# A change to a kernel

A Trainium2 kernel in raw Bass. Each change is traced through the code before it is run; then its result is given, and at the end why.

## The inputs

From the reference program:

~~~python
kernel_name = 'mk_decoder_preln_d2_seqx_r8_99a5a8'
~~~

The reference program's inputs, by name, type and shape:

~~~text
x: float32 [4, 256, 256]
ctx_2048: float32 [4, 256, 256]
itok_BxS_13_99985: int32 [4, 256]
L0_attn_Wqkv: float32 [256, 768]
L0_attn_Wo: float32 [256, 256]
L0_ffn_Wg: float32 [16, 256]
L0_ffn_W1: float32 [16, 176, 256]
L0_ffn_W3: float32 [16, 176, 256]
L0_ffn_W2: float32 [16, 256, 176]
L0_ffn_Ws1: float32 [352, 256]
L0_ffn_Ws3: float32 [352, 256]
L0_ffn_Ws2: float32 [256, 352]
L1_attn_w_qkv: float32 [768, 256]
L1_attn_w_proj: float32 [256, 256]
L1_ffn_w_gate: float32 [1024, 256]
L1_ffn_w_up: float32 [1024, 256]
L1_ffn_w_down: float32 [256, 1024]
L1_ffn_ln_weight: float32 [1024]
~~~

## The kernel

This version passes the check below. Parts that the changes do not touch are left out, as marked.

~~~python
from contextlib import ExitStack
import numpy as np
import concourse.bass as bass
from concourse import mybir
ALU = mybir.AluOpType
ACT = mybir.ActivationFunctionType
AX = mybir.AxisListType
F32 = mybir.dt.float32
F16 = mybir.dt.float16
BF16 = mybir.dt.bfloat16
I32 = mybir.dt.int32
U32 = mybir.dt.uint32
# ... lines 13 to 15 left out
B, S, D = 4, 256, 256
# ... lines 17 to 24 left out
MOE_ROWS = E0 * INTER + SHARED
MOE_TILES = -(-MOE_ROWS // P)
MOE_PAD = MOE_TILES * P
E1, F1 = 4, 256
HASH_TILES = E1 * F1 // P
# ... lines 30 to 71 left out
        self.sem, self.per = sem, per
    def at(self, turn, k):
        return turn * self.per + k
def decoder(nc, x, tok, w0, wg, ctxT, w1, w3, w2, tern, lnw, const, ident16, sel0, sel1, out):
    ctx = ExitStack()
    with ctx:
# ... lines 78 to 216 left out
        ps = ctx.enter_context(nc.psum_tensor("ps", [P, 8, 512], F32))
# ... lines 218 to 231 left out
        d_lnw = sig("d_lnw")
# ... lines 233 to 249 left out
        x_ok = sig("x_ok")
# ... lines 251 to 277 left out
        q_ev = sig("q_ev")
# ... lines 279 to 299 left out
        e_dn = sig("e_dn")
# ... lines 301 to 315 left out
        def head(it):
            b = it % B
            return (b if b < 2 else 3 * b - 3) if it < B else 3 * B + (2 * b - 1 if b else 0)
# ... lines 319 to 329 left out
        def _(sp):
# ... lines 331 to 360 left out
            sp.wait_ge(x_ok.sem, 2 * B + 2)
            sp.dma_start(lnwb[:, :], lnw[None, :].to_broadcast([P, INNER])).then_inc(d_lnw.sem, 16)
# ... lines 363 to 367 left out
        def _(g):
            def rsqrt_ln(ln):
                g.wait_ge(moments.sem, ln + 1)
                g.tensor_tensor(ve[:, :], mv[:, :, 1], half[:, 8:10], ALU.add).then_inc(veps.sem, 1)
                g.wait_ge(veps.sem, ln + 1)
                g.tensor_tensor(rstd[:, :], ve[:, :], half[:, 0:2], ALU.pow).then_inc(rstd_ok.sem, 1)
# ... lines 374 to 384 left out
            g.memset(kst[:, :, :, 48:64], 0.0)
            g.memset(zero16[:, :], 0.0)
            g.memset(mtok[:, :, :, :], 0.0)
            g.memset(ctk[:, :, :], 1.0).then_inc(k_pool.sem, 1)
            g.wait_ge(k_pool.sem, 1)
            for vt in vts:
                g.memset(vt[:, :, :, HD:HD + 1], 1.0).then_inc(k_pool.sem, 1)
            rsqrt_ln(head(0))
            g.wait_ge(c_amax.sem, 1)
            g.partition_all_reduce(cam2[:, :], cam[:, :], P, RMAX).then_inc(c_all.sem, 1)
            g.wait_ge(d_ctx.sem, 16)
            g.tensor_scalar(ch[:, :, :, :], cs[:, :, :, :], 1.0, None, ALU.mult).then_inc(c_hi.sem, 1)
            g.wait_ge(c_hi.sem, 1)
            g.tensor_tensor(cl[:, :, :, :], cs[:, :, :, :], ch[:, :, :, :], ALU.subtract).then_inc(c_lo.sem, 1)
            rsqrt_ln(head(1))
            for b in range(B):
                if b:
                    rsqrt_ln(router(b - 1))
                split_lo(b, 0)
                split_lo(b, 1)
                rsqrt_ln(context(b))
                if b < B - 2:
                    rsqrt_ln(head(b + 2))
                split_lo(b, 2)
            rsqrt_ln(router(B - 1))
            n = 0
            g.wait_ge(abs_ok.sem, B)
            g.wait_ge(cw_ok.sem, B + 1)
            g.partition_all_reduce(aall[:, :], asum[:, :], P, RADD).then_inc(p_step.sem, 1)
            g.wait_ge(p_step.sem, 1)
            g.tensor_tensor(wsc[:, 2:5], aall[:, 2:8:2], aall[:, 3:8:2], ALU.add).then_inc(p_step.sem, 1)
            g.wait_ge(p_step.sem, 2)
            g.tensor_scalar(wms[:, 2:5], wsc[:, 2:5], 1.0 / (INNER * D), 1e-5, ALU.mult, ALU.max)
            g.tensor_scalar(wms[:, 0:1], aall[:, 0:1], 1.0 / (QKV * D), 1e-5, ALU.mult, ALU.max)
            g.tensor_scalar(wms[:, 1:2], aall[:, 1:2], 1.0 / (D * D), 1e-5, ALU.mult, ALU.max).then_inc(p_step.sem, 1)
# ... lines 420 to 425 stand in the diff
                parts = [(0, QKV * KT, 0), (QKV * KT, TERN, 1)] if n == 0 else [(0, TERN, n + 1)]
                w = tstage[:, n % 2, :]
                for a, z, k in parts:
                    g.tensor_scalar(w[:, a:z], w[:, a:z], winv[:, k:k + 1], ROUND, ALU.mult, ALU.add).then_inc(p_step.sem, 1)
                step += len(parts)
                g.wait_ge(p_step.sem, step)
                g.tensor_scalar(w, w, ROUND - 1.0, ROUND + 1.0, ALU.max, ALU.min).then_inc(p_step.sem, 1)
# ... lines 433 to 446 stand in the diff
                    rsqrt_ln(5 * B + b + 1)
                if t >= 2:
                    g.wait_ge(f_q.sem, t - 1)
                for c in range(2):
                    g.wait_ge(f_h.sem, f_h.at(t, c + 1))
                    g.tensor_tensor(fw[:, j, c * 512:(c + 1) * 512], fh[:, j, c * 512:(c + 1) * 512],
                                    lnwb[:, c * 512:(c + 1) * 512], ALU.mult).then_inc(f_w.sem, 1)
                g.wait_ge(f_sq.sem, t + 1)
                g.tensor_tensor(sse[:, j:j + 1], ssq[:, j:j + 1], half[:, 10:11], ALU.add).then_inc(p_step.sem, 1)
                g.wait_ge(p_step.sem, step + t + 1)
                g.tensor_tensor(rms[:, j:j + 1], sse[:, j:j + 1], half[:, 0:1], ALU.pow).then_inc(f_p.sem, 1)
        @block.tensor
        def _(pe):
            def turn32(src, ready, value, bank=7):
                pe.wait_ge(ready, value)
                for kt in range(KT):
                    for j in range(JT):
                        mm = pe.transpose(ps[:, bank, kt * S + j * P:kt * S + (j + 1) * P],
                                          src[:, j, kt * P:(kt + 1) * P], ident)
                mm.then_inc(fT.sem, 1)
            def turn16(turn):
                pe.wait_ge(q_ok.sem, turn + 1)
                for kt in range(KT):
                    for j in range(JT):
                        mm = pe.transpose(bank16(7)[:, kt * S + j * P:kt * S + (j + 1) * P],
                                          qq[:, j, kt * P:(kt + 1) * P], id16[:, :])
                mm.then_inc(q_T.sem, 1)
            def three(out_ap, lh, ll, rh, rl):
                terms = [(lh, rh), (lh, rl), (ll, rh)]
                for n, (a, c) in enumerate(terms):
                    for kt in range(KT):
                        mm = pe.matmul(out_ap, a(kt), c(kt), start=(n == 0 and kt == 0), stop=(n == 2 and kt == KT - 1))
                return mm
            def unit(n):
                first = 8 * (n // 3)
# ... lines 482 to 574 left out
            def first_turn(it):
                if it < B:
                    turn32(y, y_ok.sem, head(it) + 1)
                else:
                    turn16(q_head(it - B))
            def project(it, j):
                if j == 0:
                    pe.wait_ge(f_lo.sem if it < B else q_ev.sem, (head(it) if it < B else q_head(it - B)) + 1)
                else:
                    pe.wait_ge(rope_ok.sem, rope_ok.at(it, 1))
                    pe.wait_ge(v_ok.sem, v_ok.at(it, 1))
                lh = lambda kt: yTh[:, kt, j * P:(j + 1) * P]
                ll = lambda kt: yTl[:, kt, j * P:(j + 1) * P]
                for bank, a, z in ((6, 0, 512), (7, 512, QKV)):
                    if it < B:
                        mm = three(ps[:, bank, 0:z - a], lh, ll, lambda kt: W(w0h, kt, a, z), lambda kt: W(w0l, kt, a, z))
                    else:
                        for kt in range(KT):
                            mm = pe.matmul(ps[:, bank, 0:z - a], lh(kt), wt[:, 0, kt * QKV + a:kt * QKV + z],
                                           start=(kt == 0), stop=(kt == 1))
                mm.then_inc(qkv_ok.sem, 1)
# ... lines 596 to 611 left out
            def phase_a(it, more, router_of=None):
                scores_exp(it, 0)
                if more:
                    if it > B:
                        pe.wait_ge(f_lo.sem, 3 * B + it - B)
                    elif 0 < it < B:
                        pe.wait_ge(x_ok.sem, 2 * it)
                    first_turn(it + 1)
                scores_exp(it, 1)
                if more and it < B:
                    project(it + 1, 0)
# ... lines 623 to 625 left out
                if more and it >= B:
                    project(it + 1, 0)
# ... lines 628 to 635 left out
                if more:
                    project(it + 1, 1)
# ... lines 638 to 657 left out
            def phase_b0(b, more):
# ... lines 659 to 676 left out
                pe.wait_ge(q_ev.sem, b + 1)
# ... lines 678 to 684 left out
            def phase_b1(b, more):
# ... lines 686 to 689 left out
                pe.wait_ge(q_ev.sem, q_output(b) + 1)
# ... lines 691 to 699 left out
            def experts(half_, tiles, first, gate, up, down, sel, weights, sums_read=None, between=()):
                t0 = half_ * 512
# ... lines 702 to 717 left out
                              start=True, stop=True).then_inc(e_c.sem, 1)
                def outer(p, par, done, last):
                    pe.wait_ge(e_lo.sem, done)
                    for j in range(4):
                        for a, c in ((0, 0), (0, 1), (1, 0)):
                            mm = pe.matmul(ps[:, j // 2, (j % 2) * D:(j % 2 + 1) * D],
                                           (hh, hl)[a][:, par, j * P:(j + 1) * P], down(c, p, par),
                                           start=False, stop=last, skip_group_check=True)
                    mm.then_inc(e_dn.sem, 1)
                for par in range(2):
                    products(0, par, first + par - 1 if first else None)
                    if between:
                        between[par]()
                    else:
                        spread(0, par)
                if between:
                    for par in range(2):
                        spread(0, par)
                if sums_read:
                    pe.wait_ge(x_ok.sem, sums_read)
                for k in range(2):
                    pe.matmul(ps[:, k, :], zero16[:, 0:P], zero16[:, :], start=True, stop=False, skip_group_check=True)
                with pe.Fori(1, tiles // 2) as p:
                    for par in range(2):
                        inner(p, par, 2 * p + (first + par - 1))
                        outer(p - 1, par, 2 * p + (first + par - 1), False)
                last = tiles // 2
                if tiles % 2:
                    inner(last, 0, first + tiles - 2)
                for i in range(2 * last - 2, tiles):
                    outer(i // 2, i % 2, first + i + 1, i == tiles - 1)
            pe.wait_ge(d_c.sem, 32)
            W = lambda t, kt, a, z: t[:, kt * QKV + a:kt * QKV + z]
            WO = lambda t, kt: t[:, 1536 + kt * D:1536 + (kt + 1) * D]
            WG = lambda t, kt: t[:, 2048 + kt * E0:2048 + (kt + 1) * E0]
# ... lines 753 to 763 stand in the diff
            pe.wait_ge(k_pool.sem, 3)
            pe.wait_ge(cw_ok.sem, 1)
            for n in range(6):
                scores_max(0, n)
            maxima_turned(0)
            for b in range(B):
                phase_a(b, b < B - 1, b - 1 if b else None)
                phase_b0(b, b < B - 1)
            def last_routed():
                logits(B - 1)
                router_turned(B - 1)
                pe.wait_ge(cw_ok.sem, B + 1)
            pe.wait_ge(wst_lo.sem, 3 * B)
            pe.wait_ge(d_sel0.sem, 16)
            for half_ in range(2):
                experts(half_, MOE_TILES, half_ * MOE_TILES,
                        lambda a, kt, p, par: (wh, wl)[a][0][:, bass.ds(p * 256 + (kt * MOE_PAD + par * P), P)],
                        lambda a, kt, p, par: (wh, wl)[a][1][:, bass.ds(p * 256 + (kt * MOE_PAD + par * P), P)],
                        lambda a, p, par: (wh, wl)[a][2][:, bass.ds(p * 512 + par * D, D)],
                        lambda p, par: sel0s[:, bass.ds(p * 256 + par * P, P)], cT, 2 * B + 1 if half_ else None,
                        () if half_ else (lambda: router_norm_turned(B - 1), last_routed))
            pe.wait_ge(tern_q.sem, 4)
            first_turn(B)
            for j in range(JT):
                project(B, j)
            for u in range(4):
                stack(B, u)
            for n in range(6):
                scores_max(B, n)
            maxima_turned(B)
            for b in range(B):
                phase_a(B + b, b < B - 1)
                phase_b1(b, b < B - 1)
            pe.wait_ge(f_lo.sem, 4 * B)
            cflat = [t[:, :, :, :].rearrange("p e k d -> p (e k d)") for t in (ch, cl)]
            for half_ in range(2):
                experts(half_, HASH_TILES, 2 * MOE_TILES + half_ * HASH_TILES,
                        lambda a, kt, p, par: cflat[a][:, bass.ds(p * 512 + (kt * D + par * P), P)], None,
                        lambda a, p, par: cflat[a][:, bass.ds(p * 512 + par * D, D)],
                        lambda p, par: sel1s[:, bass.ds(p * 256 + par * P, P)], cT1, 3 * B + 3 if half_ else None)
            def gate_up(t):
                b, j = divmod(t, 2)
                pe.wait_ge(q_ev.sem, 3 * B + b + 1)
                for c in range(2):
                    u = 2 * t + c
                    if u >= 3:
                        pe.wait_ge(f_h.sem, u - 2)
                    for w in range(2):
                        for kt in range(KT):
                            mm = pe.matmul(ps[:, 2 * (u % 3) + w, :], fyT[:, b % 2, kt, j * P:(j + 1) * P],
                                           wt[:, 1 + w, kt * INNER + c * 512:kt * INNER + (c + 1) * 512],
                                           start=(kt == 0), stop=(kt == 1))
                        mm.then_inc(f_gu.sem, 1)
            def rounded_turned(b):
                pe.wait_ge(q_ok.sem, 3 * B + b + 1)
                for kt in range(KT):
                    for j in range(JT):
                        mm = pe.transpose(bank16(6)[:, kt * S + j * P:kt * S + (j + 1) * P],
                                          qq[:, j, kt * P:(kt + 1) * P], id16[:, :])
                mm.then_inc(q_T.sem, 1)
# ... lines 824 to 829 stand in the diff
                if t:
                    pe.wait_ge(f_add.sem, t)
                pe.wait_ge(f_ev.sem, t + 1)
                for c in range(8):
# ... lines 834 to 846 stand in the diff
        @block.scalar
        def _(act):
            first_cols = KT * QKV
            def split_hi(turn, dst, bank=7):
                act.wait_ge(fT.sem, turn + 1)
                act.activation(dst, ps[:, bank, :].rearrange("p (k t) -> p k t", k=KT), ACT.Copy).then_inc(f_hi.sem, 1)
            def quantised(turn):
                act.wait_ge(q_T.sem, turn + 1)
                act.activation(yTh[:, :, :], bank16(7)[:, 0:KT * S].rearrange("p (k t) -> p k t", k=KT),
                               ACT.Copy).then_inc(q_ev.sem, 1)
            def stacks(it, j):
                act.wait_ge(rope_ok.sem, rope_ok.at(it, j + 1))
                q = rr[:, j, 0:D].rearrange("p (h c) -> p h c", h=H)
                k = rr[:, j, D:2 * D].rearrange("p (h c) -> p h c", h=H)
                act.activation(vts[it % 2][:, j, :, 0:HD], ps[:, 7, 0:D].rearrange("p (h c) -> p h c", h=H), ACT.Copy,
                               scale=1.0 if it < B else scal[:, j:j + 1]).then_inc(v_ok.sem, 1)
                for slot in range(2):
                    act.activation(qst[:, j, :, slot * HD:(slot + 1) * HD], q, ACT.Copy)
                    last = act.activation(kst[:, j, :, 2 * slot * HD:(2 * slot + 1) * HD], k, ACT.Copy)
                last.then_inc(qk_hi.sem, 1)
            def turned_queries(it, u):
                act.wait_ge(st_T.sem, st_T.at(it, 2 * u + 1))
                act.activation(qTs[it % 2][:, 4 * u:4 * u + 4, :], bank16(6)[:, :].rearrange("p (a t) -> p a t", a=4),
                               ACT.Copy).then_inc(st_a.sem, 1)
            def maxima_high(it):
                act.wait_ge(mx_ok.sem, mx_ok.at(it, 12))
                for j in range(JT):
                    last = act.activation(mtok[:, j, :, 0:H], nmx[:, j, None, :].to_broadcast([P, 2, H]), ACT.Copy)
                last.then_inc(m_hi.sem, 1)
            def maxima_turned(it):
                act.wait_ge(m_T.sem, m_T.at(it, 1))
                act.activation(mT[:, :], bank16(0, BF16)[:, 0:S], ACT.Copy).then_inc(m_ok.sem, 1)
            def exponentials(it, n):
                act.wait_ge(s_exp.sem, s_exp.at(it, n + 1))
                if n > 3:
# ... lines 882 to 886 left out
            def first_turn(it):
                if it < B:
                    split_hi(head(it), yTh[:, :, :])
# ... lines 890 to 904 left out
                act.activation(wh[n][:, b * W_SLICE:(b + 1) * W_SLICE], stage[:, n, :], ACT.Copy).then_inc(wst_hi.sem, 1)
            def phase_a(it, more, router_of=None):
                exponentials(it, 0)
                if more:
                    first_turn(it + 1)
                exponentials(it, 1)
                if router_of is not None:
                    router_hi(router_of)
                exponentials(it, 2)
                if 0 < it < B:
                    slices(it, 0)
                exponentials(it, 3)
                if router_of is not None:
                    router_exp(router_of)
                if more:
                    stacks(it + 1, 0)
                exponentials(it, 4)
                if more:
                    stacks(it + 1, 1)
                exponentials(it, 5)
                if it == 0:
                    slices(it, 0)
                if more:
                    turned_queries(it + 1, 0)
                    turned_queries(it + 1, 1)
                if it < B:
                    slices(it, 1)
                    slices(it, 2)
            def start(it):
                if it == 0:
                    act.wait_ge(d_wqkv.sem, 16)
                    act.activation(w0h[:, 0:first_cols], w0s[:, 0:first_cols], ACT.Copy).then_inc(w0_hi.sem, 1)
                first_turn(it)
                if it == 0:
                    act.wait_ge(d_w0.sem, 32)
# ... lines 940 to 949 stand in the diff
                maxima_turned(it)
            start(0)
            for b in range(B):
                more = b < B - 1
                phase_a(b, more, b - 1 if b else None)
                split_hi(context(b), yTh[:, :, :])
                if b:
                    router_turned(b - 1)
                quantised(b)
                if more:
                    maxima_high(b + 1)
                    maxima_turned(b + 1)
            router_hi(B - 1)
            router_exp(B - 1)
            router_turned(B - 1)
            def magnitudes(n):
                act.wait_ge(d_abs[n % 2].sem, 16 * (n // 2 + 1))
                if n:
                    act.wait_ge(abs_ok.sem, n)
                w = tstage[:, n % 2, :]
                act.activation(absj[:, 0:1536], w[:, 0:1536], ACT.Abs, accum_out=asum[:, 2 * n:2 * n + 1])
                act.activation(absj[:, 1536:TERN], w[:, 1536:TERN], ACT.Abs,
                               accum_out=asum[:, 2 * n + 1:2 * n + 2]).then_inc(abs_ok.sem, 1)
            def tile(n, par, recycled):
                act.wait_ge(e_a.sem, n + 1)
                act.activation(sil[:, par, :], ps[:, 2 + par, :], ACT.Silu).then_inc(e_sil.sem, 1)
                act.wait_ge(e_hc.sem, n + 1)
                if recycled:
                    act.wait_ge(e_dn.sem, n - 1)
                act.activation(hh[:, par, :], hc[:, par, :], ACT.Copy).then_inc(e_hi.sem, 1)
            def experts(tiles, first, parts=()):
                for par in range(2):
                    tile(first + par, par, first > 0)
                    if par < len(parts):
                        magnitudes(parts[par])
                with act.Fori(1, tiles // 2) as p:
                    for par in range(2):
                        tile(2 * p + (first + par), par, True)
                if tiles % 2:
                    tile(first + tiles - 1, 0, True)
                for part in parts[2:]:
                    magnitudes(part)
            experts(MOE_TILES, 0, range(4))
            experts(MOE_TILES, MOE_TILES)
            start(B)
            for b in range(B):
                more = b < B - 1
                phase_a(B + b, more)
                quantised(q_output(b))
                if more:
                    maxima_high(B + b + 1)
                    maxima_turned(B + b + 1)
                split_hi(3 * B + b, yah[:, :, b * S:(b + 1) * S])
            for half_ in range(2):
                experts(HASH_TILES, 2 * MOE_TILES + half_ * HASH_TILES)
            def rounded_turned(b):
                act.wait_ge(q_T.sem, 3 * B + b + 1)
                act.activation(fyT[:, b % 2, :, :], bank16(6)[:, 0:KT * S].rearrange("p (k t) -> p k t", k=KT),
                               ACT.Copy).then_inc(q_ev.sem, 1)
            def silu(t, c):
                b, j = divmod(t, 2)
                u = 2 * t + c
                act.wait_ge(f_gu.sem, f_gu.at(u, 1))
                act.activation(fs[:, j, c * 512:(c + 1) * 512], ps[:, 2 * (u % 3), :], ACT.Silu,
                               scale=gg[:, b % 2, 0, j:j + 1]).then_inc(f_sil.sem, 1)
            def squares(t):
                j = t % 2
                act.wait_ge(f_h.sem, f_h.at(t, 2))
                act.activation(fsq[:, j, :], fh[:, j, :], ACT.Square, scale=float(INNER) ** -0.5,
                               accum_out=ssq[:, j:j + 1]).then_inc(f_sq.sem, 1)
            def down(t):
                act.wait_ge(f_qT.sem, t + 1)
                act.activation(fqT[:, t % 2, :, :], bank16(6)[:, :].rearrange("p (c t) -> p c t", c=8),
                               ACT.Copy).then_inc(f_ev.sem, 1)
            rounded_turned(0)
            silu(0, 0)
# ... lines 1026 to 1038 stand in the diff
        @block.vector
        def _(dve):
            start, count = [0], [0]
            sites = [0]
            def alone():
                dve.tensor_copy(idle[:, sites[0]:sites[0] + 1], cst[:, 0:1])
                sites[0] += 1
            def link(ins):
                count[0] += 1
                ins.then_inc(v_step.sem, 1)
                dve.wait_ge(v_step.sem, start[0] + count[0])
            TT, TS = dve.tensor_tensor, dve.tensor_scalar
            def to_e4m3(out16, src, e, m):
                for part in range(3):
                    link(to_e4m3_part(out16, src, e, m, part))
                return to_e4m3_part(out16, src, e, m, 3)
            def to_e4m3_part(out16, src, e, m, part):
                if part == 0:
                    return TS(e.bitcast(U32), src.bitcast(U32), 0x7F800000, None, ALU.bitwise_and)
                if part == 1:
                    return TS(m, e, FP8_LEAST, FP8_ROUND, ALU.max, ALU.mult)
                if part == 2:
                    return TT(e, src, m, ALU.add)
                return TT(out16, e, m, ALU.subtract)
            def moments_of(ln, b):
                for j in range(JT):
                    last = dve.bn_stats(st[:, j, :], tile_of(b, j))
                last.then_inc(stats.sem, 1)
                dve.wait_ge(stats.sem, ln + 1)
                for j in range(JT):
                    last = dve.bn_aggr(mv[:, j, :], st[:, j, :])
                last.then_inc(moments.sem, 1)
            def normalised(ln, b, dst=y):
                dve.wait_ge(rstd_ok.sem, ln + 1)
                for j in range(JT):
                    last = TS(dst[:, j, :], tile_of(b, j), mv[:, j, 0:1], rstd[:, j:j + 1], ALU.subtract, ALU.mult)
# ... lines 1075 to 1086 left out
            def token_experts():
                dve.wait_ge(d_sel.sem, 32)
                dve.memset(tge[:, :, 0:1], 1.0)
                dve.memset(tge[:, :, E1:E1 + 1], 0.0)
                link(dve.tensor_copy(tkf[:, :], tki[:, :]))
                for e in range(1, E1):
                    last = TS(tge[:, :, e], tkf[:, :], float(e * (VOCAB // E1)), None, ALU.is_ge)
                link(last)
                TT(toh[:, :, :], tge[:, :, 0:E1], tge[:, :, 1:E1 + 1], ALU.subtract).then_inc(t_ok.sem, 1)
# ... lines 1096 to 1149 left out
            def maxima_low(it):
                dve.wait_ge(m_hi.sem, m_hi.at(it, 1))
                for j in range(JT):
                    last = TT(mtok[:, j, :, H:2 * H], nmx[:, j, None, :].to_broadcast([P, 2, H]), mtok[:, j, :, 0:H], ALU.subtract)
                last.then_inc(m_lo.sem, 1)
# ... lines 1155 to 1165 left out
            def first_norm(it):
                normalised(head(it), it % B)
                if it >= B:
                    int8(y, [(scal[:, :], 0)])
            def first_low(it):
                if it < B:
                    split_lo(head(it), yTl[:, :, :], yTh[:, :, :])
# ... lines 1173 to 1229 left out
            def phase_a(it, more, router_of=None):
# ... lines 1231 to 1233 left out
                if routes:
                    moments_of(router(router_of), router_of)
# ... lines 1236 to 1250 left out
                    context_rounded(0)
                    context_rounded(1)
                if routes:
                    router_groups(router_of)
                if more:
                    queries_keys(it + 1, 1)
                    low_parts(it + 1, 0)
                normal(it, 1)
                if more:
                    low_parts(it + 1, 1)
                if it == 0:
                    context_rounded(2)
                if more:
                    turned_keys(it + 1, 0)
                turned(it, 2)
                if more:
                    turned_keys(it + 1, 1)
                if more and it >= B:
                    maximum(it + 1, 0)
                turned(it, 3)
                normal(it, 2)
                if it == 0:
                    context_rounded(3)
                if more and it >= B:
                    maximum(it + 1, 1)
                normal(it, 3)
                if routes:
                    router_experts(router_of)
                dve.wait_ge(o_ok.sem, o_ok.at(it, 4))
            def next_maxima(it, more, ns):
                for n in ns:
                    if more:
                        maximum(it + 1, n)
            def begin(it):
                if it == 0:
                    dve.wait_ge(d_x.sem, 16)
# ... lines 1287 to 1300 stand in the diff
                    low_parts(it, j)
                for u in range(2):
                    turned_keys(it, u)
                maximum(it, 0)
                moments_of(head(it + 1), 1)
                for n in range(1, 6):
                    maximum(it, n)
                maxima_low(it)
                first_norm(it + 1)
            xj = lambda b: xs[:, bass.ds(2 * b, 2), :]
            blocks = lambda t: t[:, :, :, :].rearrange("p e k (n c) -> p (e k n) c", n=2)
            begin(0)
            dve.wait_ge(d_rest.sem, 16)
            def phase_b0(b, more):
                split_lo(context(b), yTl[:, :, :], yTh[:, :, :])
                next_maxima(b, more, (0, 1))
                dve.wait_ge(att_ok.sem, b + 1)
                TT(xj(b), xj(b), ps[:, 6, :].rearrange("p (j d) -> p j d", j=JT), ALU.add).then_inc(x_ok.sem, 1)
                dve.wait_ge(x_ok.sem, 2 * b + 1)
                moments_of(context(b), b)
                next_maxima(b, more, (2,))
                normalised(context(b), b)
                four = lambda t: t[:, :, :].rearrange("p j (k c) -> p (j k) c", k=KT)
                link(dve.tensor_reduce(am[:, 0:4], four(y), AX.X, ALU.max, apply_absolute_value=True))
                link(TS(sf[:, 0:4], am[:, 0:4], 1e-4, None, ALU.max))
                TS(sd[:, 0:4], sf[:, 0:4], 1.0 / FP8_MAX, None, ALU.mult)
                link(dve.reciprocal(ri[:, 0:4], sf[:, 0:4]))
                link(TS(sc[:, 0:4], ri[:, 0:4], FP8_MAX, None, ALU.mult))
                link(TT(four(qf), four(y), sc[:, 0:4, None].to_broadcast([P, 4, P]), ALU.mult))
                to_e4m3(qq[:, :, :].rearrange("p j d -> p (j d)"), qf[:, :, :].rearrange("p j d -> p (j d)"),
                        rA[:, :], rB[:, :]).then_inc(q_ok.sem, 1)
                if b < B - 2:
                    moments_of(head(b + 2), b + 2)
                next_maxima(b, more, (3, 4, 5))
                for j in range(JT):
                    last = TT(cmb[:, j, :, :], sd[:, 2 * j:2 * j + 2, None].to_broadcast([P, KT, 2]), csw[:, b, :, :], ALU.mult)
                link(last)
                if more:
                    maxima_low(b + 1)
                if b < B - 2:
                    first_norm(b + 2)
                dve.wait_ge(xa_ok.sem, b + 1)
                scaled = rr[:, :, :].rearrange("p j (k n c) -> p (j k n) c", k=KT, n=2)
                link(TT(scaled, ps[:, 6:8, :].rearrange("p j (k n c) -> p (j k n) c", k=KT, n=2),
                        cmb[:, :, :, :].rearrange("p j k n -> p (j k n)")[:, :, None].to_broadcast([P, 8, P]), ALU.mult))
                link(TT(xj(b), xj(b), rr[:, :, 0:D], ALU.add))
                TT(xj(b), xj(b), rr[:, :, D:2 * D], ALU.add).then_inc(x_ok.sem, 1)
                dve.wait_ge(x_ok.sem, 2 * b + 2)
            for b in range(B):
                phase_a(b, b < B - 1, b - 1 if b else None)
                phase_b0(b, b < B - 1)
            moments_of(router(B - 1), B - 1)
            normalised(router(B - 1), B - 1, yr)
            router_low(B - 1)
            router_scores(B - 1)
            router_groups(B - 1)
            router_experts(B - 1)
            def tile(n, par, up):
                dve.wait_ge(e_sil.sem, n + 1)
                if up:
                    dve.wait_ge(e_b.sem, n + 1)
                TT(hb[:, par, :], sil[:, par, :], ps[:, (4 if up else 2) + par, :], ALU.mult).then_inc(e_hb.sem, 1)
                dve.wait_ge(e_hb.sem, n + 1)
                dve.wait_ge(e_c.sem, n + 1)
                TT(hc[:, par, :], hb[:, par, :], ps[:, 6 + par, :], ALU.mult).then_inc(e_hc.sem, 1)
                dve.wait_ge(e_hi.sem, n + 1)
                TT(hl[:, par, :], hc[:, par, :], hh[:, par, :], ALU.subtract).then_inc(e_lo.sem, 1)
            def experts(tiles, first, up, half_):
                for par in range(2):
                    tile(first + par, par, up)
                with dve.Fori(1, tiles // 2) as p:
                    for par in range(2):
                        tile(2 * p + (first + par), par, up)
                if tiles % 2:
                    tile(first + tiles - 1, 0, up)
# ... lines 1376 to 1384 stand in the diff
                it, more = b + B, b < B - 1
                phase_a(it, more)
                int8(o, [(scal[:, :], 1)])
                next_maxima(it, more, (2, 3))
                dve.wait_ge(att_ok.sem, it + 1)
                for j in range(JT):
                    last = dve.scalar_tensor_tensor(tile_of(b, j), ps[:, 6, j * D:(j + 1) * D], scal[:, j:j + 1],
                                                    tile_of(b, j), ALU.mult, ALU.add)
                last.then_inc(x_ok.sem, 1)
# ... lines 1394 to 1411 stand in the diff
            def hidden(t):
                b, j = divmod(t, 2)
                for c in range(2):
                    u = 2 * t + c
                    dve.wait_ge(f_gu.sem, f_gu.at(u, 2))
                    dve.wait_ge(f_sil.sem, u + 1)
                    cols = slice(c * 512, (c + 1) * 512)
                    dve.scalar_tensor_tensor(fh[:, j, cols], ps[:, 2 * (u % 3) + 1, :], gg[:, b % 2, 1, j:j + 1],
                                             fs[:, j, cols], ALU.mult, ALU.mult).then_inc(f_h.sem, 1)
            def largest(t):
                j = t % 2
                dve.wait_ge(f_w.sem, f_w.at(t, 2))
                link(dve.tensor_reduce(ga[:, j:j + 1], fw[:, j, :], AX.X, ALU.max, apply_absolute_value=True))
            def rounded(t):
                j = t % 2
                one = slice(j, j + 1)
                dve.wait_ge(f_p.sem, t + 1)
                link(TS(gb[:, one], ga[:, one], rms[:, one], 1e-5, ALU.mult, ALU.max))
                TS(gf[:, one], gb[:, one], wms[:, 4:5], 1.0 / 127.0, ALU.mult, ALU.mult)
                link(dve.reciprocal(gc[:, one], gb[:, one]))
                link(TS(gd[:, one], gc[:, one], 127.0, rms[:, one], ALU.mult, ALU.mult))
                link(TS(ff[:, j, :], fw[:, j, :], gd[:, one], ROUND, ALU.mult, ALU.add))
                TS(fq[:, j, :], ff[:, j, :], -ROUND, 127.0, ALU.add, ALU.min).then_inc(f_q.sem, 1)
            def added(t):
                b, j = divmod(t, 2)
# ... lines 1437 to 1444 stand in the diff
                if more:
                    moments_of(5 * B + b + 1, b + 1)
                hidden(t)
                if t:
                    largest(t - 1)
                if more:
                    rounded_norm(b + 1)
                if t:
                    rounded(t - 1)
                if t >= 2:
                    added(t - 2)
            largest(2 * B - 1)
            rounded(2 * B - 1)
            added(2 * B - 2)
            added(2 * B - 1)
def kernel(x, ctx_2048, itok_BxS_13_99985, L0_attn_Wqkv, L0_attn_Wo, L0_ffn_Wg, L0_ffn_W1, L0_ffn_W3, L0_ffn_W2,
           L0_ffn_Ws1, L0_ffn_Ws3, L0_ffn_Ws2, L1_attn_w_qkv, L1_attn_w_proj, L1_ffn_w_gate, L1_ffn_w_up,
           L1_ffn_w_down, L1_ffn_ln_weight):
    import concourse.bacc as _bacc
    from concourse.bass_utils import run_bass_kernel_spmd as _run
    def rows(w):
        w = np.asarray(w)
        return np.ascontiguousarray(w.reshape(-1, P, w.shape[1]).transpose(1, 0, 2).reshape(P, -1))
    def padded(w):
        w = np.concatenate([np.asarray(a) for a in w])
        return np.concatenate([w, np.zeros((MOE_PAD - MOE_ROWS, w.shape[1]), w.dtype)])
    ctx = np.asarray(ctx_2048)
    w1 = padded([np.asarray(L0_ffn_W1).reshape(E0 * INTER, D), L0_ffn_Ws1])
    w3 = padded([np.asarray(L0_ffn_W3).reshape(E0 * INTER, D), L0_ffn_Ws3])
    w2 = padded([np.asarray(L0_ffn_W2).transpose(0, 2, 1).reshape(E0 * INTER, D), np.asarray(L0_ffn_Ws2).T])
    sel0, sel1 = selections()
    arrays = {
        "x": np.asarray(x),
        "tok": np.ascontiguousarray(np.asarray(itok_BxS_13_99985).reshape(2 * B, P).T),
        "w0": np.concatenate([rows(L0_attn_Wqkv), rows(L0_attn_Wo)], axis=1),
# ... lines 1480 to 1495 left out
~~~

## The check

Each version is built for the chip and then run in the instruction-level simulator with its race detector on. The run must end, and the outputs must be finite and agree with the reference within bounds. A version can fail by a data race, a semaphore race, a deadlock, NaN or inf, wrong values, a read of memory that it has not written, or a refusal by the build. The simulator fills memory that was never written with NaN and refuses most reads of bytes that still belong to an earlier tile. The race detector takes semaphore waits and drains, with what follows from them, as order. Queue order serves between TensorE's matmuls and transposes, except in the row-tile case below; on another engine it does not order a compute instruction's write after an earlier compute instruction's read, whatever the distance. It also counts as data races, when nothing orders them, two engines on one PSUM bank and 32-partition quadrant, reads included; two matmuls from different row tiles of one tiling mode into one bank and quadrant; and two Pool instructions in which different Q7 cores both read or both write the same 16 partitions, the cores being counted from each operand's start partition. A wait on an engine's compute instruction covers its earlier compute instructions. Most reads of SBUF or PSUM bytes last written under another tensor's name are refused, padding included.

## Change 1, to the kernel above

~~~diff
--- before.py
+++ after.py
@@ -420,6 +420,7 @@
             g.wait_ge(p_step.sem, 3)
             g.tensor_tensor(winv[:, :], wms[:, :], half[:, 2:7], ALU.pow).then_inc(p_step.sem, 1)
             g.wait_ge(p_step.sem, 4)
+            rsqrt_ln(head(B))
             step = 4
             for n in range(4):
                 g.wait_ge(d_ts[n % 2].sem, 16 * (n // 2 + 1))
@@ -433,14 +434,13 @@
                 step += 1
                 g.wait_ge(p_step.sem, step)
                 g.tensor_scalar(wt[:, n, :], w, -ROUND, None, ALU.add).then_inc(tern_q.sem, 1)
-            rsqrt_ln(head(B))
             rsqrt_ln(head(B + 1))
             for b in range(B):
                 rsqrt_ln(tail(b))
                 if b < B - 2:
                     rsqrt_ln(head(B + b + 2))
+            rsqrt_ln(5 * B)
             g.wait_ge(d_lnw.sem, 16)
-            rsqrt_ln(5 * B)
             for t in range(2 * B):
                 b, j = divmod(t, 2)
                 if j == 0 and b < B - 1:
@@ -753,11 +753,11 @@
             first_turn(0)
             pe.wait_ge(w0_lo.sem, 1)
             project(0, 0)
+            project(0, 1)
             pe.wait_ge(t_ok.sem, 1)
             for n in range(2 * B):
                 mm = pe.transpose(bank16(5)[0:E1, n * P:(n + 1) * P], toh[:, n, :], id16[:, :])
             mm.then_inc(t_T.sem, 1)
-            project(0, 1)
             for u in range(4):
                 stack(0, u)
             pe.wait_ge(k_dve.sem, 1)
@@ -824,6 +824,7 @@
             def down(t):
                 b, j = divmod(t, 2)
                 pe.wait_ge(f_q.sem, t + 1)
+                pe.wait_ge(q_ev.sem, 3 * B + min((t + 1) // 2 + 2, B))
                 for c in range(8):
                     mm = pe.transpose(bank16(6)[:, c * P:(c + 1) * P], fq[:, j, c * P:(c + 1) * P], id16[:, :])
                 mm.then_inc(f_qT.sem, 1)
@@ -834,13 +835,14 @@
                     mm = pe.matmul(ps[:, 7, 0:D], fqT[:, j, c, :], wt[:, 3, c * D:(c + 1) * D],
                                    start=(c == 0), stop=(c == 7))
                 mm.then_inc(f_dn.sem, 1)
+            pe.wait_ge(x_ok.sem, 3 * B + 4)
             rounded_turned(0)
             gate_up(0)
             for t in range(2 * B):
-                if t % 2 and t < 2 * B - 1:
-                    rounded_turned(t // 2 + 1)
                 if t < 2 * B - 1:
                     gate_up(t + 1)
+                if t % 2 == 0 and t < 2 * B - 2:
+                    rounded_turned(t // 2 + 1)
                 if t:
                     down(t - 1)
             down(2 * B - 1)
@@ -940,10 +942,10 @@
                     act.activation(w0h[:, first_cols:], w0s[:, first_cols:], ACT.Copy).then_inc(w0_hi.sem, 1)
                     act.wait_ge(k_pool.sem, 3)
                 stacks(it, 0)
+                stacks(it, 1)
                 if it == 0:
                     act.wait_ge(t_T.sem, 1)
                     act.activation(cT1[:, :], bank16(5)[0:E1, 0:T], ACT.Copy).then_inc(cw_ok.sem, 1)
-                stacks(it, 1)
                 for u in range(2):
                     turned_queries(it, u)
                 maxima_high(it)
@@ -1026,13 +1028,13 @@
             silu(0, 1)
             for t in range(2 * B):
                 more = t < 2 * B - 1
-                if t % 2 and more:
-                    rounded_turned(t // 2 + 1)
                 if more:
                     silu(t + 1, 0)
                 squares(t)
                 if more:
                     silu(t + 1, 1)
+                if t % 2 == 0 and t < 2 * B - 2:
+                    rounded_turned(t // 2 + 1)
                 if t:
                     down(t - 1)
             down(2 * B - 1)
@@ -1287,14 +1289,11 @@
                     moments_of(0, 0)
                     constants_made()
                     normalised(0, 0)
-                    token_experts()
                     first_weights_low(0)
-                else:
-                    moments_of(head(it), 0)
-                    first_norm(it)
                 first_low(it)
                 queries_keys(it, 0)
                 if it == 0:
+                    token_experts()
                     context_amax()
                 queries_keys(it, 1)
                 for j in range(JT):
@@ -1376,9 +1375,12 @@
                 dve.wait_ge(e_dn.sem, first + tiles)
                 xh = xs[:, 4 * half_:4 * half_ + 4, :].rearrange("p n d -> p (n d)")
                 TT(xh, xh, ps[:, 0:2, :].rearrange("p a c -> p (a c)"), ALU.add).then_inc(x_ok.sem, 1)
-            for half_ in range(2):
-                experts(MOE_TILES, half_ * MOE_TILES, True, half_)
+            experts(MOE_TILES, 0, True, 0)
+            dve.wait_ge(x_ok.sem, 2 * B + 1)
+            moments_of(head(B), 0)
             dve.wait_ge(p_step.sem, 4)
+            first_norm(B)
+            experts(MOE_TILES, MOE_TILES, True, 1)
             dve.wait_ge(x_ok.sem, 2 * B + 2)
             begin(B)
             for b in range(B):
@@ -1394,18 +1396,15 @@
                 next_maxima(it, more, (4, 5))
                 dve.wait_ge(x_ok.sem, b + (2 * B + 3))
                 moments_of(tail(b), b)
+                if more:
+                    maxima_low(it + 1)
                 normalised(tail(b), b, yr)
                 if b < B - 2:
                     moments_of(head(it + 2), b + 2)
-                if more:
-                    maxima_low(it + 1)
                 if b < B - 2:
                     first_norm(it + 2)
                 split_lo(3 * B + b, yal[:, :, b * S:(b + 1) * S], yah[:, :, b * S:(b + 1) * S])
-            for half_ in range(2):
-                experts(HASH_TILES, 2 * MOE_TILES + half_ * HASH_TILES, False, half_)
-            dve.wait_ge(d_lnw.sem, 16)
-            dve.wait_ge(x_ok.sem, 3 * B + 4)
+            experts(HASH_TILES, 2 * MOE_TILES, False, 0)
             def rounded_norm(b):
                 normalised(5 * B + b, b)
                 int8(y, [(gg[:, b % 2, 0, :], 2), (gg[:, b % 2, 1, :], 3)])
@@ -1437,8 +1436,11 @@
                 dve.wait_ge(f_dn.sem, t + 1)
                 dve.scalar_tensor_tensor(tile_of(b, j), ps[:, 7, 0:D], gf[:, j:j + 1], tile_of(b, j),
                                          ALU.mult, ALU.add).then_inc(f_add.sem, 1)
+            dve.wait_ge(x_ok.sem, 3 * B + 3)
             moments_of(5 * B, 0)
             rounded_norm(0)
+            experts(HASH_TILES, 2 * MOE_TILES + HASH_TILES, False, 1)
+            dve.wait_ge(x_ok.sem, 3 * B + 4)
             for t in range(2 * B):
                 b, j = divmod(t, 2)
                 more = j == 0 and b < B - 1
~~~

### Trace

1. Hunks in order.
 - Pool: `rsqrt_ln(head(B))` moves before the ternary loop; `rsqrt_ln(5 * B)` moves before the `d_lnw` wait (moments, veps, rstd_ok, ve, rstd).
 - PE start: `project(0, 1)` moves ahead of the `toh` transposes into bank 5 (banks 5, 6, 7; t_ok, t_T).
 - PE tail: `down` gains a `q_ev` wait, `x_ok` 3B+4 is awaited before `rounded_turned(0)`, and later `rounded_turned` calls move to even t after `gate_up` (bank 6).
 - Act: `stacks(it, 1)` goes before the `cT1` copy; `rounded_turned` moves after the silus.
 - DVE: `token_experts` moves after `queries_keys(0, 0)`; layer 1's first norm moves between the MoE halves; `maxima_low` moves before the tail's `normalised`; `moments_of(5 * B, 0)` and `rounded_norm(0)` move between the hash halves; the `d_lnw` wait goes.

2. Numbers. B=4, so head(0)=0, head(1)=1, head(4)=12, head(5)=13, and the final norms start at 20. x_ok is 8 after `phase_b0`, 9 and 10 after the MoE halves, 14 after `phase_b1`, and 15 and 16 after the hash halves. The new waits 2B+1=9, 3B+3=15 and 3B+4=16 match.

3. Is there a cycle around `rsqrt_ln(12)`? Pool reaches it after p_step 4, which needs `abs_ok` 4 and `cw_ok` 5. Act issues `magnitudes(2)` and `magnitudes(3)` after half 0 and before half 1, so they need nothing from DVE's half 1. Pool then waits for moments 13. DVE gives it after x_ok 9, before its own wait for p_step 4. `first_norm(B)` waits for rstd_ok 13, which Pool gives before any `d_ts` wait. SP's unseen part must already supply `d_abs` before half 1 can end, since Act's half 1 follows the magnitudes. No cycle.

4. Is the data right for that early norm? `moments_of(head(B), 0)` reads batch 0, columns 0:4 of `xs` being batches 0 and 1. They are final after the add that raises x_ok to 9, and half 1 writes only 4:8. `int8` takes the weight scale with index 0; wms is complete at p_step 3. Norm 11 comes from the last router before the experts, so stats and moments still rise in order of ln.

5. Do ve, mv or rstd race? Pool's write of ve for 12 follows moments 13. DVE issues that after norm 11's `normalised`, which waited on rstd_ok 12, the increment of the pow that read ve. The DVE reads of mv and rstd precede the `bn_stats` whose wait covers them. mv is next overwritten in `begin` for 13, after `first_norm(B)` has waited on Pool's rstd. Ordered.

6. Does the early `qq` overwrite something unread? Its previous reader is PE's turn 3, ordered before DVE by `xa_ok` 4. PE reads the new contents in `first_turn(B)`, after both halves. The second norm of the layer writes `qq` only in `begin(B)`, after project and stacks. No fault.

7. Start-up. PE runs `project(0,0)`, `project(0,1)`, then waits on t_ok. `project(0,1)` needs `rope_ok` from `queries_keys(0,0)` and `v_ok` from `stacks(0,0)`. DVE runs `queries_keys(0,0)`, `token_experts`, `context_amax`, `queries_keys(0,1)`; none of the middle ones as printed needs PE. `stacks(0,1)` needs `rope_ok` from the second. Act then waits on t_T, which PE issues right after. No cycle.

8. Bank 5: Act's copy to `cT1` can now overlap `stack(0, u)`. Does stack write bank 5? Its body is left out, but `turned_queries` reads bank 6 as a whole bank per unit, and in steady state stacking runs among the scores. The printed evidence points to 6 and 7. The scores wait on `pe.wait_ge(cw_ok.sem, 1)`, which is Act's increment on that very copy. Before that wait, nothing printed puts another access on bank 5.

9. `token_experts` itself: the memsets and tkf precede a link, whose wait covers them; `link(last)` precedes the `toh` subtract. PE still waits on t_ok. The `d_sel` wait now comes later on DVE; its name and the tki read suggest token and selection data, neither needed by `queries_keys(0,0)` in printed lines.

10. `phase_b1`: `maxima_low(it + 1)` waits on m_hi, which needs mx_ok's twelve parts (six maxima, `next_maxima` up to 5 done) and Act past `quantised(q_output(b))`. That needs PE's turn on `int8(o)`, issued earlier. The tail norm is not upstream. Afterwards `normalised(tail)` and `moments_of(head)` adjoin; the wait on `stats` lies between the reads of mv and the `bn_aggr` writes. `first_norm` follows rstd_ok, which covers the earlier instructions. Closed.

11. Hash halves: `moments_of(20)` reads batch 0 after x_ok 15; Pool reaches `rsqrt_ln(20)` without `d_lnw`. `rounded_norm(0)` raises q_ok from 12 to 13. DVE then runs half 1. PE's half 1 meanwhile waits for DVE tiles, and Act likewise; neither is needed by the norm. `lnwb` is read by Pool, which still waits on `d_lnw` before its product; no printed DVE line reads it.

12. Now q_ok 13 arrives before half 1 ends. Could PE transpose into bank 6 while DVE still reads it as `ps[:, 6 + par, :]`? PE's `x_ok` wait of 16 closes it: that add follows all DVE tile reads and its read of banks 0 and 1. Act's sil reads precede the DVE tiles.

13. Tail, PE against Act, bank 6.
 - t=0: `gate_up(1)`, `rounded_turned(1)`; `gate_up(0)` had waited for q_ev 13, so Act's read of turn 0 is over.
 - t=1: `gate_up(2)` waits q_ev 14, available; `down(0)` waits 12+min(2,4)=14.
 - t=2: `rounded_turned(2)` follows `down(0)`'s f_ev 1 wait; `down(1)` waits 15.
 - t=4: `rounded_turned(3)` after f_ev 3; `down(3)` waits 16. `down(2)` waits 15, and `down(4)` to `down(7)` wait 16.
 Every demanded count has its turn issued earlier on PE.

14. Deadlock in that tail? At t=0 PE waits q_ok 14; DVE does moments 21, `hidden(0)`, `rounded_norm(1)`. `hidden(0)` needs the pre-loop silus; Pool's t=0 begins with `rsqrt_ln(21)`. Act does `silu(1,0)`, `squares(0)`, `silu(1,1)`, then turn 1; `gate_up(1)` needs f_h 1 only. At t=2 `gate_up(3)` needs f_h 5, given by `hidden(2)` c=0; `rounded_norm(2)` needs Pool past t=1, which needs `squares(1)`, issued by Act before `down(0)`. `down(1)` needs `rounded(1)`, after `rounded_norm(2)` on DVE and after the turn on PE: same order. Act's turn 2 then `down(1)` matches PE.

15. Buffers: `rounded_norm(2)` rewrites `qq` after `hidden(2)`, whose `f_gu` comes from PE after turn 1's transposes. `fyT[:, 0]` is rewritten by Act's turn 2, whose q_T follows `gate_up(0)` and `gate_up(1)` on PE. `gg[:, 0]` was last read by silu of t=1, covered by `f_sil` 5 in `hidden(2)`. No fault.

16. No step leads to a failure. The riskiest new access is the bank 6 sharing between `rounded_turned` and `down`, closed by `pe.wait_ge(q_ev.sem, 3 * B + min((t + 1) // 2 + 2, B))` together with f_ev. Residual doubt lies in the hidden stack, `int8` and SP lines. The forecast is a pass.

Verdict before the run: it passes the check (chance of passing: 86 in 100).

### Result

The version passed the check.

## Why change 1 passed

A near version failed with a data race:

~~~text
PsumBankConflict: PSUM bank conflict (core 0): PE WRITE(ps) and the earlier DVE READ(ps) both use PSUM bank 0, partitions 0-31, and nothing orders them: the earlier instruction is DVE instruction #951 and engine PE is only synchronized with DVE instructions through #950.
Prior Instruction I-5968 : DVE TensorTensor wait:S[e_dn]>=66 out=[dt.float32@xs_49_set+1024:[[2048, 128], [1, 1024]]] in=[dt.float32@xs_49_set+1024:[[2048, 128], [1, 1024]], dt.float32@ps_set:[[4096, 128], [1, 1024]]] op=AluOpType.add  update:S[x_ok]++1
[cut]
~~~

From that version to this one:

~~~diff
--- before.py
+++ after.py
@@ -825,4 +825,5 @@
                 b, j = divmod(t, 2)
                 pe.wait_ge(f_q.sem, t + 1)
+                pe.wait_ge(q_ev.sem, 3 * B + min((t + 1) // 2 + 2, B))
                 for c in range(8):
                     mm = pe.transpose(bank16(6)[:, c * P:(c + 1) * P], fq[:, j, c * P:(c + 1) * P], id16[:, :])
@@ -835,11 +836,12 @@
                                    start=(c == 0), stop=(c == 7))
                 mm.then_inc(f_dn.sem, 1)
+            pe.wait_ge(x_ok.sem, 3 * B + 4)
             rounded_turned(0)
             gate_up(0)
             for t in range(2 * B):
-                if t % 2 and t < 2 * B - 1:
-                    rounded_turned(t // 2 + 1)
                 if t < 2 * B - 1:
                     gate_up(t + 1)
+                if t % 2 == 0 and t < 2 * B - 2:
+                    rounded_turned(t // 2 + 1)
                 if t:
                     down(t - 1)
@@ -1027,6 +1029,4 @@
             for t in range(2 * B):
                 more = t < 2 * B - 1
-                if t % 2 and more:
-                    rounded_turned(t // 2 + 1)
                 if more:
                     silu(t + 1, 0)
@@ -1034,4 +1034,6 @@
                 if more:
                     silu(t + 1, 1)
+                if t % 2 == 0 and t < 2 * B - 2:
+                    rounded_turned(t // 2 + 1)
                 if t:
                     down(t - 1)
~~~

The easiest place to break was the moved `rounded_norm(0)`. In the old kernel DVE ran `dve.wait_ge(x_ok.sem, 3 * B + 4)` before it. PE's path through q_ok, q_T and the `q_ev` wait in `gate_up(0)` therefore followed the last hash add. After the move, q_ok reaches 13 before hash half 1, so that path no longer orders PE after the add.

The add reads `ps[:, 0:2, :]`, and `gate_up(0)` starts with banks 0 and 1. The new `pe.wait_ge(x_ok.sem, 3 * B + 4)` waits for 16, the increment of that add.

The near version lacks this line and fails on exactly that. The DVE add at `xs_49_set+1024` (half 1, since 4 × 256 = 1024) raises `x_ok`, and a PE write to bank 0 is not ordered after it. PE was synchronized through #950, likely the last tile's `e_lo` increment awaited in `outer`; #951 is the add itself. The PE instruction is not printed; likely it is `gate_up(0)`'s first matmul.

The rule is the checker's: two engines on one PSUM bank and quadrant need an order. The Trainium skill's PSUM page makes the same overlap a real collision on trn2. The extra `q_ev` wait in `down` guards bank 6, because `rounded_turned` now follows `gate_up`; its absence alone was not run.

The trace in hindsight. One clause is false: step 15 says that `gg[:, 0]` was last read by the silu of t=1, but DVE's `hidden(1)` reads `gg[:, b % 2, 1, j:j + 1]` after it. The conclusion stands, because the link in `largest(0)` makes DVE wait past that read. Step 12 decided it: it quotes PE's wait for 16 and adds that the DVE add's "read of banks 0 and 1" is covered. Its question, however, was about bank 6, where `outer`'s `e_lo` waits already order PE after DVE's tile reads. The pair that the near run exposed is bank 0, and `gate_up(0)`'s write there is never named. Step 16 then calls the bank 6 sharing of `rounded_turned` and `down` the riskiest access, a guard whose removal alone was not run.

Steps 7 and 8 leaned on the left-out bodies of `queries_keys`, `context_amax` and `stack`, and step 6 on the left-out `int8` and the `xa_ok` producer. The pass settles those doubts for the simulator only.

To carry over. When work that used to sit behind a wait is moved ahead of another block, list every engine that inherited its order through that work, and check each PSUM bank that those engines write next against the block's last reader.
